# A change to a kernel

A Trainium2 kernel in Tile. Each change is traced through the code before it is run; then its result is given, and at the end why.

## The inputs

From the reference program:

~~~python
kernel_name = 'mk_recurrent_d2_jaxref_r8_5a699d'
~~~

The reference program's inputs, by name, type and shape:

~~~text
L0_attn_x: float32 [1, 1024, 256]
L0_attn_wq: float32 [256, 256]
L0_attn_wk: float32 [256, 64]
L0_attn_wv: float32 [256, 64]
L0_attn_wo: float32 [256, 256]
L0_ffn_gate: float32 [256, 32]
L0_ffn_gate_up_proj: float32 [32, 256, 192]
L0_ffn_down_proj: float32 [32, 96, 256]
L1_attn_W_qkv: float32 [256, 8192]
L1_attn_W_z: float32 [256, 4096]
L1_attn_W_b: float32 [256, 32]
L1_attn_W_a: float32 [256, 32]
L1_attn_conv_w: float32 [8192, 4]
L1_attn_dt_bias: float32 [32]
L1_attn_A_log: float32 [32]
L1_attn_norm_w: float32 [128]
L1_attn_W_out: float32 [4096, 256]
L1_ffn_Wr: float32 [256, 8]
L1_ffn_Wg: float32 [8, 256, 176]
L1_ffn_Wu: float32 [8, 256, 176]
L1_ffn_Wd: float32 [8, 176, 256]
~~~

## The kernel

This version passes the check below. Parts that the changes do not touch are left out, as marked.

~~~python
from contextlib import ExitStack
import concourse.bass as bass
import concourse.tile as tile
from concourse import mybir
from concourse.masks import make_identity
from concourse._compat import with_exitstack
F32 = mybir.dt.float32
FR = mybir.dt.float32r
BF = mybir.dt.bfloat16
AF = mybir.ActivationFunctionType
ALU = mybir.AluOpType
AX = mybir.AxisListType
PSUM = bass.MemoryType.PSUM
L0PRIO = {'A': 100}
L0MLEAD = 28
L0F = 24, 84
T, D = 1024, 256
NT = T // 128
KT = D // 128
def f32(ap):
    return ap.bitcast(F32)
class Ctx:
    pass
def pool_copy(nc, out, in_):
    n = 1
    for s in in_.shape[1:]:
        n *= s
    nc.gpsimd.affine_select(out, in_, [[0, n]], ALU.is_ge, 0.0, base=1, channel_multiplier=0)
def split_weights(nc, pool, tag, shape, loads, bufs=None, raw_bufs=None, eng=None):
    raw = pool.tile(shape, F32, tag=tag + "r", name=tag + "r", bufs=raw_bufs)
    hi = pool.tile(shape, FR, tag=tag + "h", name=tag + "h", bufs=bufs)
    lo = pool.tile(shape, FR, tag=tag + "l", name=tag + "l", bufs=bufs)
    for sel, src in loads:
        nc.sync.dma_start(sel(raw), src)
        nc.gpsimd.dma_start(sel(hi), src)
    (eng or nc.gpsimd).tensor_tensor(lo, raw, f32(hi), ALU.subtract)
    return hi, lo
def rsqrt(nc, c, out, x, shape):
    nc.gpsimd.tensor_tensor(out, x, c.mhalf.to_broadcast(shape), ALU.pow)
def newton(nc, pool, t, out, x, n):
    I32 = mybir.dt.int32
    y = pool.tile([128, n], F32, tag="rsy", name="rsy")
    nc.vector.tensor_scalar(y.bitcast(I32), x.bitcast(I32), 1, None, ALU.logical_shift_right)
    nc.vector.tensor_scalar(y.bitcast(I32), y.bitcast(I32), -1.0, float(0x5F3759DF), ALU.mult, ALU.add)
    for i in range(3):
        nc.vector.tensor_tensor(t, y, y, ALU.mult)
        nc.vector.scalar_tensor_tensor(t, t, -0.5, x, ALU.mult, ALU.mult)
        nc.vector.scalar_tensor_tensor(out if i == 2 else y, t, 1.5, y, ALU.add, ALU.mult)
def mm3(nc, out, a, b, start, stop):
    (ah, al), (bh, bl) = a, b
    nc.tensor.matmul(out, al, bh, start=start, stop=False)
    nc.tensor.matmul(out, ah, bh, start=False, stop=False)
    nc.tensor.matmul(out, ah, bl, start=False, stop=stop)
def layer_norm(nc, c, pool, x, xn):
    st = pool.tile([128, NT, 6], F32, tag="lnst", name="lnst")
    mv = pool.tile([128, NT, 2], F32, tag="lnmv", name="lnmv")
    rs = pool.tile([128, NT], F32, tag="lnrs", name="lnrs")
    H = NT // 2
# ... lines 59 to 67 left out
def transpose_split(nc, c, ps, tag, xn, hi, lo):
    for h in range(2):
        for k in range(KT):
            p = ps.tile([128, 4, 128], F32, tag=tag, name="ptr")
            for j in range(4):
                nc.tensor.transpose(p[:, j, :], xn[:, 4 * h + j, k * 128 : (k + 1) * 128], c.ident)
            sl = slice(512 * h, 512 * h + 512)
            nc.scalar.copy(hi[:, k, sl], p.rearrange("p a b -> p (a b)"))
            nc.vector.tensor_tensor(lo[:, k, sl], p.rearrange("p a b -> p (a b)"), f32(hi[:, k, sl]), ALU.subtract)
def topk_weights(nc, pool, logits, n, k, out, scale):
    e = pool.tile([128, NT, n], F32, tag="e", name="e")
    rest = pool.tile([128, NT, n], F32, tag="rest", name="rest")
    m8 = pool.tile([128, NT, 8], F32, tag="m8", name="m8")
    mx = pool.tile([128, NT], F32, tag="sm", name="mx")
# ... lines 82 to 94 left out
class Blocks:
    def __init__(self, nc, dram, name, NE, K, per=1):
        self.nc, self.NE, self.K = nc, NE, K
        self.scatters = []
        self.n = -(-(NT * K + NE - 1) // per) * per
        self.xs = dram.tile([self.n * 128 + 128, D], F32, name=name + "xs")
        self.ys = dram.tile([self.n * 128, D], F32, name=name + "ys")
    def clear(self, zero):
        to = self.xs.rearrange("(b p) d -> p b d", p=128)
        self.nc.sync.dma_start(to, zero[:, None, :].to_broadcast([128, self.n + 1, D]))
    def plan(self, keep, pool, p, w):
        nc, NE, K, NB = self.nc, self.NE, self.K, self.n
        I32 = mybir.dt.int32
        def tile(name, shape, dt=F32):
            return pool.tile(shape, dt, tag="pl" + name, name="pl" + name)
        self.wk = keep.tile([128, NT, K], F32, name="wk")
        self.to = keep.tile([128, NT, K], I32, name="to")
        self.of = keep.tile([128, NT, K], I32, name="of")
        self.expert = keep.tile([NB, 1], I32, name="expert")
        before = tile("before", [128, 128], BF)
        nc.gpsimd.memset(before, 1.0)
        nc.gpsimd.affine_select(before, before, [[1, 128]], ALU.is_gt, 0.0, base=0, channel_multiplier=-1)
# ... lines 117 to 142 left out
        slot = tile("slot", [128, NT, NE])
# ... lines 144 to 171 left out
    def scatter(self, tc, t, x, ks=None):
        ks = ks or range(self.K)
        for k in ks:
            ins = self.nc.gpsimd.indirect_dma_start(out=self.xs[:, :], out_offset=bass.IndirectOffsetOnAxis(ap=self.to[:, t, k : k + 1], axis=0),
                                                    in_=x, in_offset=None).ins
            for other in self.scatters:
                tc.declare_no_dep(ins, other, reason="different rows")
            self.scatters.append(ins)
        return self.scatters[-len(ks) :]
    def gather(self, t, k, y):
        return self.nc.gpsimd.indirect_dma_start(out=y, out_offset=None, in_=self.ys[:, :],
                                          in_offset=bass.IndirectOffsetOnAxis(ap=self.of[:, t, k : k + 1], axis=0))
class Carve:
    def __init__(self, t):
        self.t, self.at = t, 0
    def tile(self, shape, dt, tag=None, name=None):
        n = 1
        for d in shape[1:]:
            n *= d
        words = n if dt != BF else -(-n // 2)
        ap = self.t[0 : shape[0], self.at : self.at + words]
        self.at += words
        assert self.at <= self.t.shape[1]
        if dt != F32:
            ap = ap.bitcast(dt)
        if len(shape) == 3:
            ap = ap.rearrange("p (a b) -> p a b", b=shape[2])
        return ap
def l0_block(ctx, tc, c, x_d, wq, wk, wv, wo, gate, gup, dproj, x1, moe1, dbg=None):
    nc = tc.nc
    NH, NKV, HD = 32, 8, 8
    INTER, NE = 96, 32
    SC = 1.0 / (HD ** 0.5)
    const = ctx.enter_context(tc.tile_pool(name="l0c", bufs=1))
    small = ctx.enter_context(tc.tile_pool(name="l0s", bufs=2))
    kzs = [const.tile([128, 4, T], FR, tag=f"kz{i}", name=f"kz{i}") for i in range(2)]
    qaugs = [const.tile([128, NT, 4, 32], FR, tag=f"qaug{i}", name=f"qaug{i}") for i in range(2)]
    kaug = const.tile([128, NT, 4, 32], FR, tag="kaug", name="kaug")
    qp = const.tile([128, NT, 256], F32, name="qp")
    kp = const.tile([128, NT, 64], F32, name="kp")
    vaug = const.tile([128, NT, NKV, 32], F32, name="vaug")
    ytok = const.tile([128, NT, D], F32, name="ytok")
    maskm = const.tile([128, 896], BF, name="maskm")
    fo = xn = const.tile([128, NT, D], F32, name="xn")
    logits = const.tile([128, NT, NE], F32, name="logits")
    dram = ctx.enter_context(tc.tile_pool(name="l0d", bufs=1, space=bass.MemoryType.DRAM))
# ... lines 218 to 224 left out
    with tc.tile_pool(name="l0a", bufs=1) as pa, tc.tile_pool(name="l0ap", bufs=2, space=PSUM) as pp:
        x = pa.tile([128, NT, D], F32, name="x")
        xnh = pa.tile([128, KT, T], FR, name="xnh")
        xnl = pa.tile([128, KT, T], FR, name="xnl")
        zero = pa.tile([128, D], F32, name="zero")
        nc.vector.memset(zero, 0.0)
        nc.sync.dma_start(x, x_d.rearrange("(t p) d -> p t d", p=128))
        NW = NH * HD + 2 * NKV * HD + NE
# ... lines 233 to 237 left out
        wh, wl = split_weights(nc, pa, "wqkv", [128, KT, NW], loads)
# ... lines 239 to 247 left out
        for t in range(NT):
            p = pp.tile([128, NW], F32, tag="pq", name="pq")
# ... lines 250 to 256 left out
    xr = const.tile([128, NT, D], F32, name="xr")
# ... lines 258 to 260 left out
    pS = loop.enter_context(tc.tile_pool(name="pS", bufs=3, space=PSUM))
    pV = loop.enter_context(tc.tile_pool(name="pV", bufs=1, space=PSUM))
    pF = loop.enter_context(tc.tile_pool(name="pF", bufs=1, space=PSUM))
    fw = loop.enter_context(tc.tile_pool(name="fw", bufs=2))
    fh = loop.enter_context(tc.tile_pool(name="fh", bufs=2))
    at = loop.enter_context(tc.tile_pool(name="at", bufs=2))
    pl = loop.enter_context(tc.tile_pool(name="pl", bufs=1))
    last_mm = [None]
    def behind(ins):
        tc.add_manual_dep(ins, last_mm[0].ins.name, mybir.DependencyInfo(mybir.DependencyClass.Sync, mybir.DependencyReason.DATA), reason="pace")
    def experts():
        xb, gw, dw, xT, h, hT = [{} for _ in range(6)]
        def load(b):
            xb[b] = fw.tile([128, 2, D], F32, tag="xb", name="xb", bufs=3)
            gw[b] = fw.tile([128, 2, KT, 2 * INTER], F32, tag="gw", name="gw", bufs=3)
            dw[b] = fw.tile([INTER, 2, D], F32, tag="dw", name="dw", bufs=4)
            nc.sync.dma_start(xb[b], moe.xs[256 * b : 256 * b + 256, :].rearrange("(b p) d -> p b d", p=128))
            for i in range(2):
                e = nc.sync.value_load(moe.expert[2 * b + i : 2 * b + i + 1, 0:1], min_val=0, max_val=NE - 1)
                nc.sync.dma_start(gw[b][:, i], gup[bass.ds(e, 1), :, :].rearrange("o (k p) f -> p (o k) f", p=128))
                nc.sync.dma_start(dw[b][:, i], dproj[bass.ds(e, 1), :, :].rearrange("o f d -> f (o d)"))
        def bank(name):
            return pF.tile([128, 2, 256], F32, tag="pf", name=name)
        def turn_x(b):
            p = bank("pxt")
            for i in range(2):
                for k in range(KT):
                    nc.tensor.transpose(p[:, i, 128 * k : 128 * k + 128], xb[b][:, i, 128 * k : 128 * k + 128], c.ident)
            xT[b] = fh.tile([128, 2, KT, 128], F32, tag="xT", name="xT")
            nc.scalar.copy(xT[b].rearrange("p i a b -> p (i a b)"), p.rearrange("p i a -> p (i a)"))
        def up(b):
            p = bank("pg")
            for i in range(2):
                for k in range(KT):
                    nc.tensor.matmul(p[:, i, 0 : 2 * INTER], xT[b][:, i, k, :], gw[b][:, i, k, :], start=(k == 0), stop=(k == KT - 1))
            g, u = p[:, :, 0:INTER], p[:, :, INTER : 2 * INTER]
            h[b] = fh.tile([128, 2, INTER], F32, tag="h", name="h")
            nc.scalar.activation(h[b], g, AF.Tanh, scale=0.5)
            nc.vector.scalar_tensor_tensor(h[b], h[b], 1.0, g, ALU.add, ALU.mult)
            nc.vector.tensor_tensor(h[b], h[b], u, ALU.mult)
        def turn_h(b):
            p = bank("pht")
            for i in range(2):
                nc.tensor.transpose(p[0:INTER, i, 0:128], h[b][:, i, :], c.ident)
            hT[b] = fh.tile([INTER, 2, 128], F32, tag="hT", name="hT")
            nc.scalar.copy(hT[b], p[0:INTER, :, 0:128])
        def down(b):
            p = bank("pd")
            for i in range(2):
                nc.tensor.matmul(p[:, i, :], hT[b][:, i, :], dw[b][:, i, :], start=True, stop=True)
            y = fh.tile([128, 2, D], F32, tag="y", name="y")
            nc.vector.tensor_copy(y, p)
            nc.sync.dma_start(moe.ys[256 * b : 256 * b + 256, :].rearrange("(b p) d -> p b d", p=128), y)
        chosen = pl.tile([128, NT, NE], F32, tag="chosen", name="chosen")
# ... lines 315 to 331 left out
        for t in range(NT):
            for k in range(moe.K):
                y = fh.tile([128, D], F32, tag="yg", name="yg", bufs=4)
# ... lines 335 to 341 left out
    def two_banks(name):
        return pS.tile([128, 2, 512], F32, tag="p", name=name)
    def tr(dst, src, half=None):
        j0, j1 = (0, NT) if half is None else (4 * half, 4 * half + 4)
        p = two_banks("pt").rearrange("p a (b c) -> p (a b) c", c=128)
        for j in range(j0, j1):
            nc.tensor.transpose(p[:, j - j0, :], f32(src[:, j, :, :]).rearrange("p a b -> p (a b)"), c.ident)
        nc.scalar.copy(dst[:, 128 * j0 : 128 * j1], p[:, 0 : j1 - j0].rearrange("p a b -> p (a b)"))
    def row_max(g):
        qa = qaugs[g % 2]
        qT = at.tile([128, T], FR, tag="qT", name="qT")
        kT = at.tile([128, T], FR, tag="kT", name="kT", bufs=1)
        q2 = at.tile([128, T], FR, tag="q2", name="q2")
        mx = at.tile([128, NT, 4, 2], F32, tag="mx", name="mx")
        junk = at.tile([128, 512], BF, tag="junk", name="junk", bufs=1)
# ... lines 357 to 398 left out
    def attend():
        late, out = [], []
        def value(av, g, nk, kt, o, es):
            for h in range(4):
                nc.tensor.matmul(av[32 * h : 32 * h + 32, o:512], vaug[:, kt, g, :], es[h // 2][:, h % 2, : 512 - o],
                                 start=(kt == 0), stop=(kt == nk - 1), tile_position=(0, 32 * h))
        def turn(g, qb, av):
            asb = at.tile([128, 512], F32, tag="asb", name="asb")
            nc.scalar.copy(asb, av)
            yield
            p = two_banks("py")[:, 0, :].rearrange("p (a b c) -> p a b c", a=4, b=4)
            for j in range(4):
                nc.tensor.transpose(p[:, j, :, :].rearrange("p a b -> p (a b)"), asb[:, 128 * j : 128 * j + 128], c.ident)
            rd = at.tile([128, 4, 4], F32, tag="rd", name="rd")
            nc.vector.reciprocal(rd, p[:, :, :, 8])
            nc.vector.tensor_tensor(ytok[:, 4 * qb : 4 * qb + 4, 32 * g : 32 * g + 32].rearrange("p t (h d) -> p t h d", d=8),
                                    p[:, :, :, 0:8], rd[:, :, :, None].to_broadcast([128, 4, 4, 8]), ALU.mult)
            yield
        def finish():
            if out:
                next(out.pop())
            if len(late) == 2:
                for fn, end in late:
                    fn()
                late.clear()
                if end:
                    out.append(turn(*end))
                    next(out[0])
        for g in range(NKV):
            for qb in range(2):
                kz, q2 = ready[g]
                av = pV.tile([128, 512], F32, tag="av", name="av")
                nk = 4 * qb + 4
                for kt in range(nk):
# ... lines 433 to 435 left out
                    for h0 in (0, 2):
                        p = two_banks("p2")
                        diag = kt >= 4 * qb
                        for h in (h0, h0 + 1):
                            last_mm[0] = nc.tensor.matmul(p[:, h - h0, :n], kz[:, h, 128 * kt : 128 * kt + 128],
                                                          q2[:, 512 * qb + o : 512 * qb + 512], start=True, stop=not diag)
                        if diag:
                            for h in range(2):
                                nc.tensor.matmul(p[:, h, 0:128], c.identb, c.upper, start=False, stop=True)
                        e = at.tile([128, 2, 512], F32, tag="pe", name="pe", bufs=7)
                        nc.scalar.activation(e[:, :, :n], p[:, :, :n], AF.Exp, scale=SC)
                        es.append(e)
                        yield
                    finish()
                    late.append(((lambda a=(av, g, nk, kt, o, es): value(*a)), (g, qb, av) if kt == nk - 1 else None))
                    yield
        for _ in range(3):
# ... lines 453 to 455 left out
    def row_maxima():
        for g in range(NKV):
            yield from row_max(g)
    streams = {"M": row_maxima(), "A": attend(), "F": experts()}
    def run(order):
        for s in order:
            with ExitStack() as st:
                if s in L0PRIO:
                    st.enter_context(tc.high_priority(offset=L0PRIO[s]))
                next(streams[s], None)
    with tc.manual_schedule(engines={mybir.EngineType.PE, mybir.EngineType.SP}):
# ... lines 467 to 470 left out
        for u in range(steps):
            m = max(0, min(32 * NKV, 32 * (u + 1) // 12 + min(13 + 5 * u, L0MLEAD)) - done)
            done += m
            n = 2 * moe.n
            f = n * max(0, min(f1, u + 1) - f0) // (f1 - f0) - n * max(0, min(f1, u) - f0) // (f1 - f0) if u < f1 else 1 + u % 2
            if 4 <= u < 21:
                f = 1
# ... lines 478 to 480 left out
    tail = ctx.enter_context(tc.tile_pool(name="tail", bufs=1))
    pT = ctx.enter_context(tc.tile_pool(name="pT", bufs=2, space=PSUM))
    yh = tail.tile([128, KT, T], FR, name="yh")
    yl = tail.tile([128, KT, T], FR, name="yl")
    transpose_split(nc, c, pT, "pt", ytok, yh, yl)
    for t in range(NT):
        ts = slice(128 * t, 128 * t + 128)
        pf = fo[:, t, :]
        pss = pT.tile([128, D], F32, tag="pss", name="pss")
        for k in range(KT):
            mm3(nc, pss, (yh[:, k, ts], yl[:, k, ts]), (woh[0][:, k, :], woh[1][:, k, :]), k == 0, k == KT - 1)
        th = tail.tile([128, D], F32, tag="gt", name="gt", bufs=2)
        nc.scalar.activation(th, pf, AF.Tanh, scale=0.5)
        nc.vector.scalar_tensor_tensor(th, th, 1.0, pf, ALU.add, ALU.mult)
        nc.vector.scalar_tensor_tensor(th, pss, 0.5, th, ALU.mult, ALU.mult)
# ... lines 496 to 498 left out
def setup_consts(nc, pool):
    c = Ctx()
    c.ident = pool.tile([128, 128], F32, name="ident")
    make_identity(nc, c.ident)
    c.mhalf = pool.tile([128, 1], F32, name="mhalf")
    nc.vector.memset(c.mhalf, -0.5)
    c.mone = pool.tile([128, 1], F32, name="mone")
    nc.vector.memset(c.mone, -1.0)
    c.identb = pool.tile([128, 128], BF, name="identb")
    nc.vector.tensor_copy(c.identb, c.ident)
    c.upper = pool.tile([128, 128], BF, name="upper")
# ... lines 510 to 512 left out
PBUFS = {'C': 3, 'R': 3, 'B': 2}
PS = {'plan': 'C', 'prs': 'C', 'pc': 'C', 'pxt': 'C', 'pg': 'C', 'pht': 'C', 'pe': 'B', 'pkk': 'B', 'pm': 'B', 'pm2': 'B', 'pm3': 'B', 'pkq': 'R', 'pt': 'R', 'pk': 'R', 'pw': 'R', 'ps': 'R', 'pz': 'C', 'pto': 'C', 'pout': 'C', 'pd': 'C', 'pfs': 'R'}
WINDOWS = True
FSEG = (12, 11)
NB = {'k0': 4, 'k1': 4, 'q0': 2, 'q1': 3, 'v': 8, 'm': 4, 'b': 3, 'd': 14, 'yh': 1, 'yl': 1, 'gz': 2, 'w': 3, 'S': 3, 'kd': 3, 'bv': 3, 'wr': 1, 'st': 1, 'bt': 1}
GPRIO = 2000
RPRIO = 300
XPRIO = 150
START = (("P", 8, 0, 0.3), ("K", 2, 0.03, 0.1), ("U", 1, 0.11, 0.11), ("S", 8, 0.12, 0.31), ("F", 52, 0.5, 1), ("X", 32, 0.3, 0.5),
         ("V", 9, 0.3, 0.62), ("Q", 5, 0.6, 0.75), ("U", 1, 0.76, 0.76), ("I", 6, 0.78, 0.95), ("K", 1, 0.85, 0.85), ("K", 2, 0.9, 0.97),
         ("U", 1, 0.98, 0.98))
STEP = (("R", 72, 0, 1), ("K", 2, 0, 0.03), ("L", 1, 0.04, 0.04), ("U", 1, 0.085, 0.085), ("O", 1, 0.05, 0.05), ("O", 22, 0.11, 0.56),
        ("O", 2, 0.57, 0.61), ("P", 4, 0, 0.1), ("P", 3, 0.1, 0.2), ("P", 1, 0.28, 0.28), ("X", 32, 0.28, 0.4), ("V", 1, 0.3, 0.3),
        ("V", 4, 0.42, 0.6), ("Q", 1, 0.47, 0.47), ("V", 4, 0.7, 0.86), ("Q", 3, 0.55, 0.72), ("I", 6, 0.02, 0.26), ("I", 6, 0.83, 1.01),
        ("K", 1, 0.76, 0.76), ("K", 2, 0.8, 0.84), ("U", 1, 0.86, 0.86), ("L", 1, 0.87, 0.87))
LAST = (("R", 72, 0, 1), ("I", 6, 0.02, 0.26), ("L", 1, 0.04, 0.04), ("U", 1, 0.085, 0.085), ("O", 1, 0.05, 0.05), ("O", 22, 0.1, 0.46),
        ("O", 2, 0.47, 0.51), ("O", 1, 0.52, 0.52), ("O", 12, 0.6, 0.88), ("F", 48, 0.1, 0.7), ("E", 8, 0.73, 0.98), ("O", 2, 0.995, 1),
        ("E", 1, 1.001, 1.001), ("E", 4, 1.02, 1.08), ("O", 10, 1.1, 1.4), ("E", 4, 1.5, 1.6))
STEP0 = tuple(x for x in STEP if x[0] != "O" and (x[0] != "L" or x[2] > 0.5))
def l1_block(ctx, tc, c, x1, moe, wba, wqkv, wz, wb, wa, convw, dtb, alog, normw, wout, wr, wg, wu, wd, out, x1_done=lambda: None):
    nc = tc.nc
    NV, NK = 32, 16
    NE, INTER = 8, 176
    NG = NK // 2
    const = ctx.enter_context(tc.tile_pool(name="l1c", bufs=1))
    dram = ctx.enter_context(tc.tile_pool(name="l1d", bufs=1, space=bass.MemoryType.DRAM))
    tiny = ctx.enter_context(tc.tile_pool(name="l1t", bufs=2))
    xnh = const.tile([128, KT, T], FR, name="xnh")
    xnl = const.tile([128, KT, T], FR, name="xnl")
    x1d = dram.tile([T, D], F32, name="x1d")
    xnd = dram.tile([T, D], F32, name="xnd")
    sTd = dram.tile([2, 2, 128, 512], F32, name="sTd")
    nc.sync.dma_start(x1d.rearrange("(t p) d -> p t d", p=128), x1)
    tri_l = const.tile([128, 128], FR, name="tri_l")
    nc.gpsimd.memset(f32(tri_l), 1.0)
    nc.gpsimd.affine_select(tri_l, f32(tri_l), [[-1, 128]], ALU.is_gt, 0.0, base=0, channel_multiplier=1)
    cw = const.tile([128, 64, 4], F32, name="cw")
    nc.sync.dma_start(cw, convw.rearrange("(n p) k -> p n k", p=128))
    nw = const.tile([128, 1], F32, name="nw")
    nc.sync.dma_start(nw, normw.rearrange("(p o) -> p o", o=1))
    nc.vector.tensor_scalar(nw, nw, 0.5 * 128**0.5, None, ALU.mult)
    beta = const.tile([128, NT, NV], F32, name="beta")
    gs = const.tile([128, NT, NG, 2, 4], FR, name="gs")
    eG = const.tile([128, NT, NV], F32, name="eG")
    eR = const.tile([128, NT, NV], F32, name="eR")
    eC = const.tile([128, NT, NV], F32, name="eC")
    wpool = ctx.enter_context(tc.tile_pool(name="w", bufs=2))
    kp = ctx.enter_context(tc.tile_pool(name="k", bufs=1))
    qp = ctx.enter_context(tc.tile_pool(name="q", bufs=1))
    yp = ctx.enter_context(tc.tile_pool(name="y", bufs=1))
    vp = ctx.enter_context(tc.tile_pool(name="v", bufs=NB["v"]))
    pools = {"C": ctx.enter_context(tc.tile_pool(name="pC", bufs=PBUFS["C"], space=PSUM))}
    qss = const.tile([128, NK, NT], F32, name="qss")
    turn = {}
    def ps(name, shape):
        ks = PS[name]
        turn[name] = turn.get(name, -1) + 1
        k = ks[turn[name] % len(ks)]
        return pools[k].tile(shape, F32, tag="p" + k, name=name)
    scratch = Carve(yp.tile([128, 1024], F32, tag="st", name="scratch", bufs=NB["st"]))
    logits = scratch.tile([128, NT, NE], F32)
    win = [None, [], []]
    silus, pend, sT = [], [], {}
    def do_silus():
        while silus:
            d = silus.pop(0)
            table("silu", nc.scalar.activation(d, d, AF.Silu))
    def order_only(ins, before):
        tc.add_manual_dep(ins, before.name, mybir.DependencyInfo(mybir.DependencyClass.NoSync, mybir.DependencyReason.DATA), reason="order")
    last_b, last_p = [None], [None]
    def table(kind, ins):
        if not WINDOWS:
            return
        if kind != win[0]:
            win[0], win[1], win[2] = kind, win[2], []
        for before in win[1]:
            order_only(ins.ins, before)
        win[2].append(ins.ins)
    def load_w(src, cols, eng=None):
        return split_weights(nc, wpool, "w", [128, KT, 256], [(lambda t: t, src[:, cols].rearrange("(k p) n -> p k n", p=128))],
                             bufs=NB["w"], raw_bufs=NB["wr"], eng=eng or nc.vector)
    def project(p, w, j, tsl):
        js = slice(128 * j, 128 * j + 128)
        for k in range(KT):
            mm3(nc, p, (w[0][:, k, js], w[1][:, k, js]), (xnh[:, k, tsl], xnl[:, k, tsl]), k == 0, k == KT - 1)
    lasts = {}
    def conv_half(w, j, n, h, d):
        p = ps("pc", [128, 512])
        project(p, w, j, slice(512 * h, 512 * h + 512))
        if h:
            nc.scalar.activation(d[:, 3:512], p[:, 3:512], AF.Copy, scale=cw[:, n, 3:4])
            nc.vector.scalar_tensor_tensor(d[:, 0:3], p[:, 0:3], cw[:, n, 3:4], lasts.pop(n), ALU.mult, ALU.add)
        else:
            nc.scalar.activation(d, p, AF.Copy, scale=cw[:, n, 3:4])
        for i in (2, 1, 0):
            o = 3 - i
            nc.vector.scalar_tensor_tensor(d[:, o:512], p[:, 0 : 512 - o], cw[:, n, i : i + 1], d[:, o:512], ALU.mult, ALU.add)
        if not h:
            last = lasts[n] = tiny.tile([128, 3], F32, tag="last", name="last", bufs=6)
            nc.vector.tensor_scalar(last, p[:, 509:512], cw[:, n, 0:1], None, ALU.mult)
            for i in (1, 2):
                nc.vector.scalar_tensor_tensor(last[:, 0 : 3 - i], p[:, 509 + i : 512], cw[:, n, i : i + 1], last[:, 0 : 3 - i], ALU.mult, ALU.add)
        silus.append(d)
    def early(g):
        return None if g else nc.gpsimd
    class Group:
        pass
    def half(pool, tag, h):
        return pool.tile([128, 512], F32, tag=tag + str(h), name=tag, bufs=NB[tag + str(h)])
    def late_q(g, G):
        w = load_w(wqkv, slice(256 * g, 256 * g + 256))
        yield
        G.q[1][1] = half(qp, "q", 1)
        conv_half(w, 1, 2 * g + 1, 1, G.q[1][1])
        yield
    def proj_k(g, G):
        G.k = [[None, None], [None, None]]
        w = load_w(wqkv, slice(2048 + 256 * g, 2048 + 256 * g + 256), early(g))
        yield
        for h in range(2):
            for j in range(2):
                G.k[j][h] = half(kp, "k", h)
                conv_half(w, j, 16 + 2 * g + j, h, G.k[j][h])
                yield
    def proj_q(g, G):
        G.q = [[None, None], [None, None]]
        w = load_w(wqkv, slice(256 * g, 256 * g + 256), early(g))
        yield
        for j in range(2):
            for h in range(2 - (g > 0 and j)):
                G.q[j][h] = half(qp, "q", h)
                conv_half(w, j, 2 * g + j, h, G.q[j][h])
                yield
    def proj_v(g, G):
        G.v = []
        def load(j):
            return load_w(wqkv, slice(4096 + 512 * g + 256 * j, 4096 + 512 * g + 256 * j + 256), early(g + j))
        nxt = load(0)
        yield
        for j in range(2):
            w = nxt
            G.v.append([vp.tile([128, 2, 512], F32, tag="v", name="v") for _ in range(2)])
            for i in range(2):
                for h in range(2):
                    conv_half(w, i, 32 + 4 * g + 2 * j + i, h, G.v[j][h][:, i, :])
                    if not j and i and not h:
                        nxt = load(1)
                    yield
    def decay(g, cc):
        p = ps("pe", [128, 512])
        for i in range(2):
            b = rc.tile([128, 4, 128], FR, tag="b", name="b", bufs=NB["b"])
            last_b[0] = nc.gpsimd.affine_select(b, f32(gs)[:, cc, g, i, :, None].to_broadcast([128, 4, 128]), [[0, 4], [1, 128]], ALU.is_ge, 0.0,
                                                base=0, channel_multiplier=-1)
            nc.tensor.matmul(p, tri_l, b.rearrange("p a b -> p (a b)"), start=(i == 0), stop=False)
        nc.tensor.matmul(p.rearrange("p (a b) -> p a b", b=128), c.identb, c.upper[:, None, :].to_broadcast([128, 4, 128]), start=False, stop=True)
        d = rc.tile([128, 4, 128], F32, tag="d", name="d", bufs=NB["d"])
        table("exp", nc.scalar.activation(d.rearrange("p a b -> p (a b)"), p, AF.Exp))
        return d
    def pre(g, G):
        G.m = [mp.tile([128, 16, 128], F32, tag="m", name="m") for _ in range(2)]
        G.cf = cf = rc.tile([128, NT, 4], F32, tag="cf", name="cf")
        G.kn = kn = rc.tile([128, NT, 2], F32, tag="kn", name="kn")
        hs = slice(4 * g, 4 * g + 4)
        kss = rc.tile([128, NT, 2], F32, tag="kss", name="kss")
        G.kss = kss
        for cc in range(NT):
# ... lines 680 to 686 left out
            for j in range(2):
                junk = rc.tile([128, 128], BF, tag="junk", name="junk")
                nc.vector.tensor_tensor_reduce(junk, p[:, j, :], c.ident, 1.0, 1e-6, ALU.mult, ALU.add, accum_out=kss[:, cc, j : j + 1])
            nc.vector.reciprocal(rk, kss[:, cc])
            nc.vector.scalar_tensor_tensor(cf[:, cc].rearrange("p (a b) -> p a b", b=2), beta[:, cc, hs].rearrange("p (a b) -> p a b", b=2),
                                           -1.0, rk[:, :, None].to_broadcast([128, 2, 2]), ALU.mult, ALU.mult)
            m4 = G.m[cc // 4][:, 4 * (cc % 4) : 4 * (cc % 4) + 4, :]
            for u in range(4):
                nc.vector.scalar_tensor_tensor(m4[:, u], p[:, u // 2, :], cf[:, cc, u : u + 1], d[:, u, :], ALU.mult, ALU.mult)
            yield
    def solve(g, G):
        kss, kn = G.kss, G.kn
        knf, kssf = (t.rearrange("p a b -> p (a b)") for t in (kn, kss))
        newton(nc, tiny, G.spare, knf, kssf, 2 * NT)
        nc.gpsimd.tensor_tensor(knf, knf, kssf, ALU.mult)
        nc.gpsimd.tensor_tensor(kn[:, 0], kn[:, 0], c.mone.to_broadcast([128, 2]), ALU.mult)
        Adt = bt.tile([128, 2048], F32, tag="b0", name="Ad")
        Ad = Adt[:, 0:1024].rearrange("p (a b) -> p a b", b=32)
        Ab = bt.tile([128, 32, 32], F32, tag="b1", name="Ab")
        X = bt.tile([128, 32, 32], F32, tag="b2", name="X")
        tmp = Adt[:, 1024:1296]
        for h in range(2):
            for i in range(4):
                s = slice(32 * i, 32 * i + 32)
                nc.scalar.copy(Ad[s, 16 * h : 16 * h + 16], G.m[h][s, :, s])
        nc.vector.transpose(Ab.rearrange("p s t -> p t s"), Ad.rearrange("p u t -> p t u"))
        nc.gpsimd.memset(X, 0.0)
        nc.gpsimd.memset(X.rearrange("p a b -> p (a b)")[:, 0:1024:33], 1.0)
        for j in range(31):
            n, m = 31 - j, j + 1
            t = tmp[:, 0 : n * m].rearrange("p (a b) -> p a b", b=m)
            nc.gpsimd.tensor_tensor(t, Ab[:, j, j + 1 : 32, None].to_broadcast([128, n, m]),
                                    X[:, j, None, 0:m].to_broadcast([128, n, m]), ALU.mult)
            nc.gpsimd.tensor_tensor(X[:, j + 1 : 32, 0:m], X[:, j + 1 : 32, 0:m], t, ALU.add)
            yield
        Un = bt.tile([128, 32, 64], F32, tag="b0", name="Un")
        Ut = bt.tile([128, 32, 32], F32, tag="b1", name="Ut")
# ... lines 724 to 729 left out
    def inverse(g, G):
        P = bt.tile([128, 32, 32], F32, tag="b2", name="P")
        for h in range(2):
            yield from inverse_half(G, h, P)
    def inverse_half(G, h, P):
        Un, Ut = G.Un, G.Ut
        us = slice(16 * h, 16 * h + 16)
        M = G.m[h]
# ... lines 738 to 741 left out
        for u in range(16):
            uu = 16 * h + u
            nc.tensor.matmul(p[32:64, u, :], M[0:32, u, 32:64], Un[0:32, uu, 0:32], start=True, stop=True, tile_position=(0, 32))
            nc.tensor.matmul(p[96:128, u, :], M[64:96, u, 96:128], Un[64:96, uu, 0:32], start=True, stop=True, tile_position=(64, 96))
        nc.scalar.copy(P[32:64, us, :], p[32:64])
        nc.scalar.copy(P[96:128, us, :], p[96:128])
        yield
# ... lines 749 to 773 left out
    def recs(g, G):
        G.S = [None, None]
        G.oss = rc.tile([128, 2, 2, NT], F32, tag="oss", name="oss")
        hs = slice(4 * g, 4 * g + 4)
        st = {}
        def chan(cc):
            return cc // 4, slice(128 * (cc % 4), 128 * (cc % 4) + 128)
        def scores(cc):
            hf, ch = chan(cc)
            p = ps("pkq", [128, 2, 128])
            for j in range(2):
                nc.tensor.matmul(p[:, j, :], G.k[j][hf][:, ch], G.q[j][hf][:, ch], start=True, stop=True)
            m4 = G.d[cc].rearrange("p (a b) t -> p a b t", b=2)
            nc.vector.tensor_tensor(m4, p[:, :, None, :].to_broadcast([128, 2, 2, 128]), m4, ALU.mult)
        def turn(cc, j):
# ... lines 789 to 794 left out
            kd = rc.tile([128, 2, 128], F32, tag="kd", name="kd", bufs=NB["kd"])
            bv = rc.tile([128, 2, 128], F32, tag="bv", name="bv", bufs=NB["bv"])
            nc.scalar.activation(bv, pt[:, 1:3, :], AF.Copy, scale=G.kn[:, cc, j : j + 1])
            for i in range(2):
                nc.scalar.activation(kd[:, i, :], pt[:, 0, :], AF.Copy, scale=eR[:, cc, h0 + i : h0 + i + 1])
            sq = rc.tile([128, 128], BF, tag="sq", name="sq")
            nc.scalar.activation(sq, pt[:, 3, :], AF.Square, accum_out=qss[:, 2 * g + j, cc : cc + 1])
            st[cc, j] = kd, bv
        def state(cc, j):
# ... lines 804 to 806 left out
            kd, bv = st[cc, j]
            if not cc:
                return
            pk = ps("pk", [128, 2, 2, 128])
# ... lines 811 to 816 left out
            for i in range(2):
                nc.scalar.activation(v[:, i, :], pk[:, 1, i, :], AF.Copy, scale=eG[:, cc, h0 + i : h0 + i + 1])
        def delta(cc, j):
            kd, bv = st[cc, j]
            pw = st[cc, j, 0] = ps("pw", [128, 2, 2, 128])
            for i in range(2):
                nc.tensor.matmul(pw[:, 0, i, :], G.m[cc // 4][:, 4 * (cc % 4) + 2 * j + i, :], bv[:, i, :], start=True, stop=True)
            with tc.high_priority(offset=RPRIO):
                for i in range(2):
                    nc.scalar.activation(bv[:, i, :], pw[:, 0, i, :], AF.Copy, scale=G.cf[:, cc, 2 * j + i : 2 * j + i + 1])
        def update(cc, j):
            hf, ch = chan(cc)
            h0 = 4 * g + 2 * j
            kd, W = st.pop((cc, j))
            pm, pS = (st[cc, j, 0][:, i] for i in range(2))
            del st[cc, j, 0]
# ... lines 833 to 837 left out
            if cc + 1 < NT:
                S2 = rc.tile([128, 2, 128], F32, tag="S", name="S", bufs=NB["S"])
                with tc.high_priority(offset=RPRIO):
                    if cc:
                        for i in range(2):
                            nc.vector.scalar_tensor_tensor(S2[:, i, :], G.S[j][:, i, :], eC[:, cc, h0 + i : h0 + i + 1], pS[:, i, :], ALU.mult, ALU.add)
                    else:
                        nc.vector.tensor_copy(S2, pS)
                G.S[j] = S2
            o = G.v[j][hf][:, :, ch]
            if cc:
                nc.vector.tensor_tensor(o, o, pm, ALU.add)
            else:
                nc.vector.tensor_copy(o, pm)
            for i in range(2):
                sq = rc.tile([128, 128], BF, tag="sq", name="sq")
# ... lines 854 to 880 left out
    def outp(g, G):
        def load(j):
            h0 = 4 * g + 2 * j
            return load_w(wz, slice(128 * h0, 128 * h0 + 256)), split_weights(nc, wpool, "w", [128, 2, D], [
                (lambda t: t, wout[128 * h0 : 128 * h0 + 256, :].rearrange("(i p) d -> p i d", p=128))], bufs=NB["w"], raw_bufs=NB["wr"], eng=nc.vector)
        parts = [(0, 4), (4, 8)] if g == NG - 1 else [(0, 8)]
        units = [(j, hf) for c0, c1 in parts for j in range(2) for hf in range(c0 // 4, c1 // 4)]
        nxt = load(0)
        if g == NG - 1:
            for hf in range(2):
                sT[hf] = vp.tile([128, 2, 512], F32, tag="v", name="sT")
                nc.sync.dma_start(sT[hf], sTd[hf].rearrange("d p t -> p d t"))
        yield
        for c0, c1 in parts:
            n = c1 - c0
            rs = rc.tile([128, 2, 2, n], F32, tag="rs", name="rs")
            qe = rc.tile([128, 2, n], F32, tag="qe", name="qe")
            ins = nc.gpsimd.tensor_scalar(qe, qss[:, 2 * g : 2 * g + 2, c0:c1], 1.6384e-2, 1.6384e-8, ALU.mult, ALU.add)
            order_only(ins.ins, last_b[0].ins)
            for j in range(2):
                nc.gpsimd.tensor_tensor(rs[:, j], G.oss[:, j, :, c0:c1], qe[:, j, None, :].to_broadcast([128, 2, n]), ALU.add)
            rf = rs.rearrange("p j a b -> p (j a b)")
            newton(nc, tiny, ps("prs", [128, 4 * n]), rf, rf, 4 * n)
            for j in range(2):
                for hf in range(c0 // 4, c1 // 4):
                    i = units.index((j, hf))
                    if not i or units[i - 1][0] != j:
                        ws = nxt
                    if i + 1 < len(units) and units[i + 1][0] != j:
                        nxt = load(units[i + 1][0])
                    yield from out_half(g, G, j, hf, rs[:, j, :, 4 * hf - c0 : 4 * hf - c0 + 4], *ws)
            yield from pend.pop()()
    def out_half(g, G, j, hf, rs, wzj, woj):
        tsl = slice(512 * hf, 512 * hf + 512)
        gzs = []
        for i in range(2):
            o = G.v[j][hf][:, i, :].rearrange("p (c d) -> p c d", d=128)
            ins = nc.gpsimd.tensor_tensor(o, o, rs[:, i, :, None].to_broadcast([128, 4, 128]), ALU.mult)
            order_only(ins.ins, last_b[0].ins)
            p = ps("pz", [128, 512])
            project(p, wzj, i, tsl)
            gz = yp.tile([128, 512], F32, tag="gz", name="gz", bufs=NB["gz"])
            nc.scalar.activation(gz, p, AF.Tanh, scale=0.5)
            nc.vector.scalar_tensor_tensor(gz, gz, 1.0, p, ALU.add, ALU.mult)
            gzs.append((o, gz))
            yield
        if pend:
            yield from pend.pop()()
        yh = yp.tile([128, 2, 512], FR, tag="yh", name="yh", bufs=NB["yh"])
        yl = yp.tile([128, 2, 512], FR, tag="yl", name="yl", bufs=NB["yl"])
        for i, (o, gz) in enumerate(gzs):
            pt = ps("pto", [128, 4, 128])
            for q in range(4):
                nc.tensor.transpose(pt[:, q, :], o[:, q, :], c.ident)
            nc.vector.scalar_tensor_tensor(gz, gz, nw, pt.rearrange("p a b -> p (a b)"), ALU.mult, ALU.mult)
            nc.scalar.copy(yh[:, i, :], gz)
            last_p[0] = nc.gpsimd.tensor_tensor(yl[:, i, :], gz, f32(yh[:, i, :]), ALU.subtract)
            yield
        pend.append(lambda: project_out(g, j, hf, yh, yl, woj))
    def project_out(g, j, hf, yh, yl, woj):
        woh, wol = woj
        if g < NG - 1:
            st = yp.tile([128, 2, 512], F32, tag="st", name="st", bufs=NB["st"])
        for dd in range(2):
# ... lines 945 to 951 left out
            if g == NG - 1:
                nc.vector.tensor_tensor(sT[hf][:, dd, :], sT[hf][:, dd, :], p, ALU.add)
            else:
                nc.scalar.copy(st[:, dd, :], p)
            if not dd:
                yield
        if g == NG - 1:
# ... lines 959 to 961 left out
        if 2 * g + j == 0:
            nc.gpsimd.dma_start(dst, st)
        else:
            nc.gpsimd.dma_start(dst, st, accum_op=ALU.add)
        yield
    def ffn():
        b0 = 0
        for i, cnt in enumerate(FSEG):
            yield from ffn_blocks(b0, b0 + cnt, places(i))
            b0 += cnt
    HF = INTER // 2
    class Place:
        pass
    def places(last):
        out = []
        if last:
            dws = [rc.tile([128, 512], F32, tag="d", name="fdw", bufs=NB["d"]) for _ in range(2)]
        else:
            v = vp.tile([128, 2, 512], F32, tag="v", name="fdw")
            dws = [v[:, i, :] for i in range(2)]
        hold = mp.tile([128, 2, 1024], F32, tag="m", name="fin")
        work = mp.tile([128, 2, 1024], F32, tag="m", name="fwork")
# ... lines 984 to 991 left out
    def ffn_blocks(b0, b1, place):
        xb, gw, dw, xT, h, hT = [{} for _ in range(6)]
        def load(b):
            q = place[b % 2]
            xb[b] = q.xb
            gw[b] = q.gw.rearrange("p (k g f) -> p k g f", k=KT, g=2)
            dw[b] = q.dw[0:HF].rearrange("p (k d) -> p k d", k=2)
            nc.sync.dma_start(xb[b], moe.xs[128 * b : 128 * b + 128, :])
            e = nc.sync.value_load(moe.expert[b : b + 1, 0:1], min_val=0, max_val=NE - 1)
            for i, w in enumerate((wg, wu)):
                nc.sync.dma_start(gw[b][:, :, i, :], w[bass.ds(e, 1), :, :].rearrange("o (k p) f -> p (o k) f", p=128))
            nc.sync.dma_start(dw[b], wd[bass.ds(e, 1), :, :].rearrange("o (k p) d -> p (o k) d", p=HF))
        def turn_x(b):
            p = ps("pxt", [128, 512])
            for k in range(KT):
                nc.tensor.transpose(p[:, 128 * k : 128 * k + 128], xb[b][:, 128 * k : 128 * k + 128], c.ident)
            q = place[b % 2]
            xT[b] = q.xT.rearrange("p (k t) -> p k t", k=KT)
            h[b] = q.h
            nc.scalar.copy(q.xT, p[:, 0:256])
        def up(b):
            p = ps("pg", [128, 512])
            for k in range(KT):
                nc.tensor.matmul(p[:, 0 : 2 * INTER], xT[b][:, k, :], gw[b][:, k].rearrange("p g f -> p (g f)"), start=(k == 0), stop=(k == KT - 1))
            g, u = p[:, 0:INTER], p[:, INTER : 2 * INTER]
            nc.scalar.activation(h[b], g, AF.Tanh, scale=0.5)
            nc.vector.scalar_tensor_tensor(h[b], h[b], 1.0, g, ALU.add, ALU.mult)
            nc.vector.tensor_tensor(h[b], h[b], u, ALU.mult)
        def turn_h(b):
            p = ps("pht", [128, 512])
            for k in range(2):
                nc.tensor.transpose(p[0:HF, 128 * k : 128 * k + 128], h[b][:, HF * k : HF * k + HF], c.ident)
            hT[b] = place[b % 2].hT
            nc.scalar.copy(hT[b][0:HF], p[0:HF, 0:256])
        def down(b):
            hy = hT[b]
            p = ps("pd", [128, 512])
            for k in range(2):
                nc.tensor.matmul(p[:, 0:D], hy[0:HF, 128 * k : 128 * k + 128], dw[b][:, k, :], start=(k == 0), stop=(k == 1))
            y = place[b % 2].y
            nc.scalar.copy(y, p[:, 0:D])
            nc.sync.dma_start(moe.ys[128 * b : 128 * b + 128, :], y)
        load(b0)
# ... lines 1035 to 1052 left out
    def all_groups(unit, *lists):
        for g in range(NG):
            yield from unit(g, Gs[g])
    def flush():
        while True:
            do_silus()
            yield
    def routing():
        chosen = scratch.tile([128, NT, NE], F32)
        topk_weights(nc, scratch, logits, NE, 2, chosen, 0.5)
        moe.plan(const, scratch, ps("plan", [128, 2, NT * NE]), chosen)
        yield
    def ending():
        fo = [half(kp, "k", i % 2) for i in range(4)]
        xr = [rc.tile([128, 512], F32, tag="d", name="xr", bufs=NB["d"]) for _ in range(4)]
        def of(tiles, t):
            return tiles[t // 2][:, 256 * (t % 2) : 256 * (t % 2) + 256]
        for t in range(NT):
            nc.sync.dma_start(of(xr, t), x1d[128 * t : 128 * t + 128, :])
        for t in range(NT):
            y = rc.tile([128, 512], F32, tag="d", name="yg", bufs=NB["d"])
# ... lines 1074 to 1091 left out
    streams = {"K": all_groups(proj_k), "L": (x for g in range(1, NG) for x in late_q(g, Gs[g])), "P": all_groups(pre), "X": all_groups(solve), "I": all_groups(inverse), "V": all_groups(proj_v),
               "Q": all_groups(proj_q), "R": all_groups(recs), "O": all_groups(outp), "F": ffn(), "U": flush(), "E": ending(), "T": routing()}
    def weave(*lists):
        items = []
        for s, n, a, b in lists:
            items += [(a + (b - a) * (i + 0.5) / n, s) for i in range(n)]
        for _, s in sorted(items, key=lambda x: x[0]):
            with tc.high_priority(offset=XPRIO if s == "X" else 0):
                next(streams[s], None)
    with tc.tile_pool(name="l1a", bufs=1) as pa, tc.tile_pool(name="l1ap", bufs=2, space=PSUM) as pp:
        tri_u = pa.tile([128, 128], F32, name="tri_u")
        nc.gpsimd.memset(tri_u, 1.0)
        nc.gpsimd.affine_select(tri_u, tri_u, [[1, 128]], ALU.is_ge, 0.0, base=0, channel_multiplier=-1)
        ones = pa.tile([128, 128], F32, name="ones")
        nc.vector.memset(ones, 1.0)
        xn = pa.tile([128, NT, D], F32, name="xn")
        ba = pa.tile([128, NT, 72], F32, name="ba")
        g = pa.tile([128, NT, NV], F32, name="g")
        t0 = pa.tile([128, NT, NV], F32, name="t0")
        t1 = pa.tile([128, NT, NV], F32, name="t1")
        t2 = pa.tile([128, NT, NV], F32, name="t2")
        dt = pa.tile([128, NV], F32, name="dt")
        ea = pa.tile([128, NV], F32, name="ea")
# ... lines 1115 to 1117 left out
        wh, wl = wba
# ... lines 1119 to 1123 left out
        with tc.high_priority(offset=GPRIO):
            for h in range(2):
                p = pp.tile([128, 4, 72], F32, tag="pq", name="pq")
# ... lines 1127 to 1155 left out
            for m, e in ((tri_u, eG), (f32(tri_l), eR), (ones, eC)):
                p = pp.tile([128, NT * NV], F32, tag="ptr", name="pg")
# ... lines 1158 to 1160 left out
    mp = ctx.enter_context(tc.tile_pool(name="m", bufs=NB["m"]))
    bt = ctx.enter_context(tc.tile_pool(name="bt", bufs=NB["bt"]))
    rc = ctx.enter_context(tc.tile_pool(name="rc", bufs=2))
    for k in "RB":
        pools[k] = ctx.enter_context(tc.tile_pool(name="p" + k, bufs=PBUFS[k], space=PSUM))
    def scatters():
        for t in range(NT):
            xt = rc.tile([128, D], F32, tag="kd", name="xt", bufs=NB["kd"])
            nc.sync.dma_start(xt, xnd[128 * t : 128 * t + 128, :])
            for ins in moe.scatter(tc, t, xt):
                order_only(ins, last_b[0].ins)
            yield
# ... lines 1173 to 1183 left out
):
    nc = tc.nc
    c = setup_consts(nc, ctx.enter_context(tc.tile_pool(name="cst", bufs=1)))
    with ExitStack() as hold:
        xp = hold.enter_context(tc.tile_pool(name="xp", bufs=1, side="right"))
        x1 = xp.tile([128, NT, D], F32, name="x1")
        moe1 = Blocks(nc, ctx.enter_context(tc.tile_pool(name="x1d", bufs=1, space=bass.MemoryType.DRAM)), "l1", 8, 2)
# ... lines 1191 to 1198 left out
_INS = ["L0_attn_x", "L0_attn_wq", "L0_attn_wk", "L0_attn_wv", "L0_attn_wo", "L0_ffn_gate", "L0_ffn_gate_up_proj",
# ... lines 1200 to 1202 left out
_OUTS = [((1, 1024, 256), "float32")]
def kernel(**inputs):
# ... lines 1205 to 1211 left out
    for name in _INS:
        a = _np.ascontiguousarray(inputs[name])
        arrays[f"in_{name}_dram"] = a
        args.append(nc.dram_tensor(f"in_{name}_dram", a.shape, _mybir.dt.from_np(a.dtype), kind="ExternalInput").ap())
    for i, (shape, dtype) in enumerate(_OUTS):
        dt = _mybir.dt.from_np(_np.dtype(dtype))
        args.append(nc.dram_tensor(f"out_{i}_dram", shape, dt, kind="ExternalOutput").ap())
# ... lines 1219 to 1224 left out
~~~

## The check

Each version is built for the chip and then run in the instruction-level simulator with its race detector on. The run must end, and the outputs must be finite and agree with the reference within bounds. A version can fail by a data race, a semaphore race, a deadlock, NaN or inf, wrong values, a read of memory that it has not written, or a refusal by the build. The simulator fills memory that was never written with NaN and refuses most reads of bytes that still belong to an earlier tile. Tile gives a tile its slot at its first write; tiles of one tag take their slots in the order in which the code first writes them, while other ready work may be reordered; a deadlock over slots is found when the kernel is built.

## Change 1, to the kernel above

~~~diff
--- before.py
+++ after.py
@@ -522,9 +522,9 @@
          ("V", 9, 0.3, 0.62), ("Q", 5, 0.6, 0.75), ("U", 1, 0.76, 0.76), ("I", 6, 0.78, 0.95), ("K", 1, 0.85, 0.85), ("K", 2, 0.9, 0.97),
          ("U", 1, 0.98, 0.98))
 STEP = (("R", 72, 0, 1), ("K", 2, 0, 0.03), ("L", 1, 0.04, 0.04), ("U", 1, 0.085, 0.085), ("O", 1, 0.05, 0.05), ("O", 22, 0.11, 0.56),
-        ("O", 2, 0.57, 0.61), ("P", 4, 0, 0.1), ("P", 3, 0.1, 0.2), ("P", 1, 0.28, 0.28), ("X", 32, 0.28, 0.4), ("V", 1, 0.3, 0.3),
-        ("V", 4, 0.42, 0.6), ("Q", 1, 0.47, 0.47), ("V", 4, 0.7, 0.86), ("Q", 3, 0.55, 0.72), ("I", 6, 0.02, 0.26), ("I", 6, 0.83, 1.01),
-        ("K", 1, 0.76, 0.76), ("K", 2, 0.8, 0.84), ("U", 1, 0.86, 0.86), ("L", 1, 0.87, 0.87))
+        ("O", 2, 0.57, 0.61), ("P", 4, 0, 0.1), ("P", 3, 0.1, 0.2), ("P", 1, 0.235, 0.235), ("X", 32, 0.236, 0.35), ("V", 1, 0.3, 0.3),
+        ("V", 4, 0.42, 0.6), ("Q", 1, 0.47, 0.47), ("V", 4, 0.68, 0.84), ("Q", 3, 0.53, 0.69), ("I", 6, 0.83, 1.01), ("I", 6, 0.02, 0.235),
+        ("K", 1, 0.8, 0.8), ("K", 2, 0.86, 0.9), ("U", 1, 0.92, 0.92), ("L", 1, 0.93, 0.93))
 LAST = (("R", 72, 0, 1), ("I", 6, 0.02, 0.26), ("L", 1, 0.04, 0.04), ("U", 1, 0.085, 0.085), ("O", 1, 0.05, 0.05), ("O", 22, 0.1, 0.46),
         ("O", 2, 0.47, 0.51), ("O", 1, 0.52, 0.52), ("O", 12, 0.6, 0.88), ("F", 48, 0.1, 0.7), ("E", 8, 0.73, 0.98), ("O", 2, 0.995, 1),
         ("E", 1, 1.001, 1.001), ("E", 4, 1.02, 1.08), ("O", 10, 1.1, 1.4), ("E", 4, 1.5, 1.6))
@@ -599,19 +599,18 @@
     def conv_half(w, j, n, h, d):
         p = ps("pc", [128, 512])
         project(p, w, j, slice(512 * h, 512 * h + 512))
-        if h:
-            nc.scalar.activation(d[:, 3:512], p[:, 3:512], AF.Copy, scale=cw[:, n, 3:4])
-            nc.vector.scalar_tensor_tensor(d[:, 0:3], p[:, 0:3], cw[:, n, 3:4], lasts.pop(n), ALU.mult, ALU.add)
-        else:
-            nc.scalar.activation(d, p, AF.Copy, scale=cw[:, n, 3:4])
+        nc.scalar.activation(d, p, AF.Copy, scale=cw[:, n, 3:4])
+        if not h:
+            last = lasts[n] = tiny.tile([128, 3], F32, tag="last", name="last", bufs=6)
+            nc.scalar.copy(last, p[:, 509:512])
         for i in (2, 1, 0):
             o = 3 - i
             nc.vector.scalar_tensor_tensor(d[:, o:512], p[:, 0 : 512 - o], cw[:, n, i : i + 1], d[:, o:512], ALU.mult, ALU.add)
-        if not h:
-            last = lasts[n] = tiny.tile([128, 3], F32, tag="last", name="last", bufs=6)
-            nc.vector.tensor_scalar(last, p[:, 509:512], cw[:, n, 0:1], None, ALU.mult)
-            for i in (1, 2):
-                nc.vector.scalar_tensor_tensor(last[:, 0 : 3 - i], p[:, 509 + i : 512], cw[:, n, i : i + 1], last[:, 0 : 3 - i], ALU.mult, ALU.add)
+        if h:
+            add = tiny.tile([128, 3, 3], F32, tag="add", name="add", bufs=3)
+            nc.gpsimd.tensor_tensor(add, lasts.pop(n)[:, :, None].to_broadcast([128, 3, 3]), cw[:, n, None, 0:3].to_broadcast([128, 3, 3]), ALU.mult)
+            for i in range(3):
+                nc.gpsimd.tensor_tensor(d[:, 0 : 3 - i], d[:, 0 : 3 - i], add[:, i:3, i], ALU.add)
         silus.append(d)
     def early(g):
         return None if g else nc.gpsimd
~~~

### Trace

1. The diff, hunk by hunk.
 - `STEP`: the last `P` moves from 0.28 to 0.235. `X` moves from 0.28–0.4 to 0.236–0.35. The second four `V` move to 0.68–0.84 and the three `Q` to 0.53–0.69. The early six `I` end at 0.235 and are listed after the late six. `K` moves to 0.8 and 0.86–0.9, the second `U` to 0.92 and the second `L` to 0.93. Tags in play: `d`, `m`, `b0`–`b2`, `w`, `v`, `q0`, `q1`, `k0`, and PSUM pools B, R and C.
 - `conv_half`: the activation covers all of `d` in both halves, and `last` holds raw `p[:, 509:512]`, copied by ScalarE. In half 1 a new tile `add` [128, 3, 3] (tag `add`, 3 slots) and four GpSimd operations replace the VectorE update of `d[:, 0:3]`.

2. Arithmetic of the carry. Old code: `last[0] = c0*p509 + c1*p510 + c2*p511`, `last[1] = c0*p510 + c1*p511`, `last[2] = c0*p511`. New code: `lasts.pop(n)[:, :, None]` varies over axis a and `cw[:, n, None, 0:3]` over axis i, so `add[a, i] = p[509+a] * c_i`. The loop adds `add[:, i:3, i]` to `d[:, 0 : 3 - i]`.
 - i=0: d0, d1, d2 receive p509·c0, p510·c0, p511·c0.
 - i=1: d0, d1 receive p510·c1, p511·c1.
 - i=2: d0 receives p511·c2.
 The totals match the old ones term by term, with shapes 3, 2 and 1 on both sides. Only rounding order differs.

3. Is `d[:, 0:3]` complete in half 1? `nc.scalar.activation(d, p, AF.Copy, scale=cw[:, n, 3:4])` now writes all 512 columns, so d0..d2 hold c3·p. The VectorE loop then adds in-half terms from column o = 1, 2, 3. The GpSimd additions come after it in code and overlap it in columns 1 and 2; Tile's access history orders them. `silus.append(d)` follows, so the Silu comes after the additions.

4. Legality. GpSimd must not touch PSUM, as the Trainium skill states in its PSUM page. `last`, `cw`, `add` and `d` are all SBUF tiles; the only PSUM read of the carry is `nc.scalar.copy(last, p[:, 509:512])`, on ScalarE. Broadcast inputs in three dimensions appear on GpSimd in `solve` too, with `X[:, j, None, 0:m]`. Can the four consecutive Pool operations see stale bytes across cores? Each reads only the partitions that its own core wrote, because the operations are elementwise per partition; the GPSIMD page's hazard concerns partitions of a different core.

5. Slots of `last` (6) and `add` (3). `proj_k` emits both h=0 convolutions before h=1, so it has two pending, which cross the step boundary. `proj_q` leaves one pending for `late_q`. `proj_v` has one at a time, and `proj_q` j=0 at most one. The new times give at most three pending across the boundary and at most two in mid-step, below 6. Each `add` dies inside its own call. Growth is nine words per slot, so a space sum is skipped.

6. Silu flushes. `weave` sorts by time, so the swapped listing of the `I` entries changes nothing. `K` h=0 convolutions fall at 0.87 and 0.89, the last `V` at 0.82 and the last `Q` at 0.663, all before `U` at 0.92. The next step's `P` at 0.0125 therefore gets flushed k halves. `K` h=1 at 0.0075 and 0.0225 and the late q at 0.04 are flushed at 0.085, before the fifth `P` at 0.117. `STEP0` keeps an `L` with `x[2] > 0.5`, and 0.93 satisfies that.

7. Order between `I`, `P` and `X`. The early `I` items end at 0.217, the last `P` is at 0.235, and `X` runs from 0.2378 to 0.348. So `inverse` has had its twelve items before `solve` asks for `b0`, each with one slot, and `pre` has had its eight before `solve` reads `G.m` and `kss`. The late `I` starts at 0.845, after `X`. Between the last `P` and the first `X` no `R` or `O` item falls: the nearest `R` are 0.229 and 0.243, the nearest `O` 0.2225 and 0.2429. So `G.spare`, set in unprinted lines, sees the same neighbours as before.

8. Slots of `d` (14). Eight belong to the group in `recs`, eight to the next group in `pre`; the seventh new one needs one release and the eighth two. `R` has 72 items over 8 chunks, about 9 each behind the first turns and scores, so chunk 1 ends near 0.27–0.285 (the item layout of `recs` is partly left out). The eighth `decay` was at 0.28 and is now at 0.235, possibly ahead in code of the last reader of the chunk-1 tile. Does that close a cycle?

9. The first write of that tile is the Exp activation. While it waits it holds a `pe` tile in pool B, which has two slots. The printed `recs` names `pkq`, `pt`, `pk`, `pw` are all in R, so chunk 1 needs nothing from B. Nor does it need the next group's m, d or `solve`. The `table` edges make later Silus follow the Exp, and those are at 0.92. `last_b` points at the select, which needs only its b slot and the matmul, not the d slot. Even with PE in code order, the decay matmuls write `pe` and do not wait for d. The waiting Exp is therefore released by work independent of it: a delay, no cycle.

10. Weight slots `w` (3). `V` load at 0.3 finds `wo0` (until 0.386), `wz1` and `wo1` live, as before. `Q` load at 0.47 follows the last `wz1` use at 0.468. `V` load 1 at 0.5325 waits for the first V weights, last read at 0.5775, independent of it. `K` at 0.8 finds only the second V weights, until 0.82. `L` at 0.93 finds only K's. None needs its own successor.

11. Data slots. The first new `q0` tile is at 0.557 instead of 0.578; it needs readers of chunks 0–3, which end by about 0.5 with 9 items each. `k0` at 0.87 is later than before, hence safer. The second `v` pair starts at 0.70, after the last `O` at 0.60. `q1` at 0.61 takes the third slot, with two in use by the current group.

12. Forecast. The carry algebra closes exactly, operands are legal, and the moved times keep each producer before its consumer. The riskiest new access is the eighth `d` tile at 0.235, closed by `PS` placing every printed name of `recs` in R. Residual doubt lies in unprinted parts of `pre`, `recs` and `inverse_half`. A pass is expected.

Verdict before the run: it passes the check (chance of passing: 87 in 100).

### Result

The version passed the check. It also gave the right result on a Trainium2 chip.

## Why change 1 passed

A near version deadlocked:

~~~text
DeadlockException: Deadlock detected!
Tile X_7617 (needed by I-7627, InstMemset from kernel.py::713) is waiting for a slot of tag 'b2' of pool 'bt' (bufs=1); all of that tag's slots are held by P_6832.
Tile wh_8230 (needed by I-8233, InstDMACopy from kernel.py::35) is waiting for a slot of tag 'wh' (without tag= or offset=, a tile's tag is its name) of pool 'w' (bufs=3); all of that tag's slots are held by wh_7733, wh_7878, wh_7952.
Tile wr_8470 (needed by I-8473, InstDMACopy from kernel.py::34) is waiting for a slot of tag 'wr' (without tag= or offset=, a tile's tag is its name) of pool 'w' (bufs=1); all of that tag's slots are held by wr_8229.
[cut]
~~~

From that version to this one (the hunks that bear on the fault; 3 others are left out):

~~~diff
--- before.py
+++ after.py
@@ -522,8 +522,8 @@
          ("V", 9, 0.3, 0.62), ("Q", 5, 0.6, 0.75), ("U", 1, 0.76, 0.76), ("I", 6, 0.78, 0.95), ("K", 1, 0.85, 0.85), ("K", 2, 0.9, 0.97),
          ("U", 1, 0.98, 0.98))
-STEP = (("R", 72, 0, 1), ("K", 2, 0, 0.03), ("L", 1, 0.04, 0.04), ("U", 1, 0.085, 0.085), ("O", 1, 0.05, 0.05), ("O", 22, 0.2, 0.6),
-        ("O", 2, 0.6, 0.63), ("P", 4, 0, 0.1), ("P", 4, 0.1, 0.22), ("X", 32, 0.23, 0.35), ("V", 1, 0.3, 0.3), ("V", 4, 0.42, 0.6),
-        ("Q", 1, 0.47, 0.47), ("V", 4, 0.68, 0.84), ("Q", 3, 0.53, 0.69), ("I", 6, 0.83, 1.01), ("I", 6, 0.02, 0.26), ("K", 1, 0.8, 0.8),
-        ("K", 2, 0.86, 0.9), ("U", 1, 0.92, 0.92), ("L", 1, 0.93, 0.93))
+STEP = (("R", 72, 0, 1), ("K", 2, 0, 0.03), ("L", 1, 0.04, 0.04), ("U", 1, 0.085, 0.085), ("O", 1, 0.05, 0.05), ("O", 22, 0.11, 0.56),
+        ("O", 2, 0.57, 0.61), ("P", 4, 0, 0.1), ("P", 3, 0.1, 0.2), ("P", 1, 0.235, 0.235), ("X", 32, 0.236, 0.35), ("V", 1, 0.3, 0.3),
+        ("V", 4, 0.42, 0.6), ("Q", 1, 0.47, 0.47), ("V", 4, 0.68, 0.84), ("Q", 3, 0.53, 0.69), ("I", 6, 0.83, 1.01), ("I", 6, 0.02, 0.235),
+        ("K", 1, 0.8, 0.8), ("K", 2, 0.86, 0.9), ("U", 1, 0.92, 0.92), ("L", 1, 0.93, 0.93))
 LAST = (("R", 72, 0, 1), ("I", 6, 0.02, 0.26), ("L", 1, 0.04, 0.04), ("U", 1, 0.085, 0.085), ("O", 1, 0.05, 0.05), ("O", 22, 0.1, 0.46),
         ("O", 2, 0.47, 0.51), ("O", 1, 0.52, 0.52), ("O", 12, 0.6, 0.88), ("F", 48, 0.1, 0.7), ("E", 8, 0.73, 0.98), ("O", 2, 0.995, 1),
~~~

The printed lines point first at the hand-over of `bt`, where `b0`, `b1` and `b2` have one slot each. `inverse` keeps `P` in `b2` through both calls of `inverse_half`; the next group's `solve` asks for `X` in the same tag. The early `I` items are the last to use `P`, and `X` gets no slot until they are done.

In the passing `STEP` they are issued before the first `X` item. `("I", 6, 0.02, 0.235)` puts the last at 0.217 and `("X", 32, 0.236, 0.35)` puts the first at 0.238, with the last `P` at 0.235.

The near version had `("I", 6, 0.02, 0.26)` and `("X", 32, 0.23, 0.35)`: last `I` at 0.240, first `X` at 0.232. Three `X` items fell before it. Its message names that pair: `X_7617` waits for a slot of `b2` held by `P_6832`. The rule comes from the code (one slot) and the message.

What kept the remaining `I` work from releasing `P` is not named; the output is cut. The `wh_8230` and `wr_8470` waits are likely consequences, `wr_8229` probably belonging to the same `split_weights` call as `wh_8230`. The near version also differed in its `O` and `P` times and in three hunks that are not printed, and no run separates these.

The new carry is sound too: `add[a, i]` is p[509+a]·c_i, giving the old terms, and GpSimd touches only SBUF.

The trace in hindsight. The forecast was right. Step 7: early `I` ends at 0.217, `X` starts at 0.2378, with one slot per `b` tag; these recount correctly. It named `b0` as what `solve` asks for; the near version's message names `b2`, to which the same ordering applies. 

Steps 8 and 9 rested on partly left-out lines of `recs` and `pre`: nine `R` items per chunk, and no pool B use in chunk 1. The pass settles that no slot cycle forms there in the build, and the chip run that the outputs were right. It does not confirm those item counts.

To carry over. When stream times in a weave table move, compute each item's midpoint and check that no item on the pinned PE needs a slot that only a later item on PE frees.
